# A change to a kernel

A Trainium2 kernel in raw Bass for eight cores. Each change is traced through the code before it is run; then its result is given, and at the end why.

## The inputs

From the reference program:

~~~python
kernel_name = 'mk_macaron_d1_jaxref_1024_ad44dd'
def setup_inputs(seed: int = 0):
    np.random.seed(seed)
    _w = jnp.asarray
    def _L0_attn_setup():
        import jax, jax.numpy as jnp
        import numpy as np
        EMBED_DIM = 1024
        NUM_HEADS = 16
        D_K = EMBED_DIM // NUM_HEADS
        MAX_LEN = 1024
        BATCH = 4
        SEQ = 1024
        key = jax.random.key(seed)
        ks = jax.random.split(key, 6)
        s = 1.0 / np.sqrt(EMBED_DIM)
        return {'x': jax.random.normal(ks[0], (BATCH, SEQ, EMBED_DIM), jnp.float32), 'Wq': jax.random.normal(ks[1], (EMBED_DIM, EMBED_DIM), jnp.float32) * s, 'bq': jnp.zeros((EMBED_DIM,), jnp.float32), 'Wk': jax.random.normal(ks[2], (EMBED_DIM, EMBED_DIM), jnp.float32) * s, 'bk': jnp.zeros((EMBED_DIM,), jnp.float32), 'Wv': jax.random.normal(ks[3], (EMBED_DIM, EMBED_DIM), jnp.float32) * s, 'bv': jnp.zeros((EMBED_DIM,), jnp.float32), 'Wo': jax.random.normal(ks[4], (EMBED_DIM, EMBED_DIM), jnp.float32) * s, 'bo': jnp.zeros((EMBED_DIM,), jnp.float32), 'rel_table': jax.random.normal(ks[5], (2 * MAX_LEN - 1, D_K), jnp.float32)}
    _L0_attn_in = _L0_attn_setup()
    def _L0_ffn_setup():
        import jax, jax.numpy as jnp
        import numpy as np
        DM = 1024
        NEXPERTS = 32
        EXPERTSETS = 4
        EXPERTSIZE = 32
        BATCH, SEQ = (4, 2048)
        key = jax.random.key(seed)
        k0, k1, k2, k3 = jax.random.split(key, 4)
        scale = 0.02
        x = jax.random.normal(k0, (BATCH, SEQ, DM), jnp.float32)
        controller = jax.random.normal(k1, (DM, NEXPERTS, EXPERTSETS), jnp.float32) * scale
        f1 = jax.random.normal(k2, (DM, NEXPERTS, EXPERTSETS, EXPERTSIZE), jnp.float32) * scale
        bias = jnp.zeros((NEXPERTS, EXPERTSETS, EXPERTSIZE), jnp.float32)
        f2 = jax.random.normal(k3, (NEXPERTS, EXPERTSETS, EXPERTSIZE, DM), jnp.float32) * scale
        return {'x': x, 'controller': controller, 'f1': f1, 'bias': bias, 'f2': f2}
    _L0_ffn_in = _L0_ffn_setup()
    _d = {
        "L0_attn_x": _L0_attn_in["x"],
        "L0_attn_Wq": _L0_attn_in["Wq"],
        "L0_attn_bq": _L0_attn_in["bq"],
        "L0_attn_Wk": _L0_attn_in["Wk"],
        "L0_attn_bk": _L0_attn_in["bk"],
        "L0_attn_Wv": _L0_attn_in["Wv"],
        "L0_attn_bv": _L0_attn_in["bv"],
        "L0_attn_Wo": _L0_attn_in["Wo"],
        "L0_attn_bo": _L0_attn_in["bo"],
        "L0_attn_rel_table": _L0_attn_in["rel_table"],
        "L0_ffn_controller": _L0_ffn_in["controller"],
        "L0_ffn_f1": _L0_ffn_in["f1"],
        "L0_ffn_bias": _L0_ffn_in["bias"],
        "L0_ffn_f2": _L0_ffn_in["f2"],
    }
    _x0 = _d["L0_attn_x"]
    _d["L0_attn_x"] = jax.random.normal(jax.random.fold_in(jax.random.key(seed), 1), (8, 2048, 1024), dtype=_x0.dtype)
    del _x0
    return _d
~~~

## The kernel

This version passes the check below. Parts that the changes do not touch are left out, as marked.

~~~python
import numpy as np
from contextlib import ExitStack
import concourse.bass as bass
import concourse.mybir as mybir
from concourse.bass_utils import run_bass_kernel_spmd
from concourse.ap import AP
F32 = mybir.dt.float32
AF = mybir.ActivationFunctionType
ALU = mybir.AluOpType
AX = mybir.AxisListType
S = 2048
DM = 1024
NPAIR = 8
NT = 16
NES = 128
TG = 32
FF = 32
NG = 64
QW = 2175
SCRW = 52736
class Bld:
    ENGS = ("sync", "gpsimd", "tensor", "vector", "scalar")
# ... lines 23 to 27 left out
        self.cnt = {}
    def sem(self, name):
        self.sems[name] = self.stack.enter_context(self.nc.semaphore(name))
        self.cnt[name] = 0
    def wait(self, eng, semname, val):
        if val is None or val <= 0:
            return
        s = self.sems[semname]
        self.th[eng].append(lambda e, s=s, v=val: e.wait_ge(s, v))
    def op(self, eng, fn, inc=None, n=1):
        if inc is None:
            self.th[eng].append(fn)
            return None
        self.cnt[inc] += n
        s = self.sems[inc]
        self.th[eng].append(lambda e, fn=fn, s=s, n=n: fn(e).then_inc(s, n))
        return self.cnt[inc]
    def dma(self, eng, out, in_, inc):
        return self.op(eng, lambda e, o=out, i=in_: e.dma_start(out=o, in_=i),
                       inc=inc, n=16)
def build_nc():
    nc = bass.Bass("TRN2", target_bir_lowering=False)
    x = nc.dram_tensor("x", [S, DM], F32, kind="ExternalInput").ap()
    wqt = nc.dram_tensor("wqt", [DM, DM], F32, kind="ExternalInput").ap()
    wkt = nc.dram_tensor("wkt", [DM, DM], F32, kind="ExternalInput").ap()
    wvt = nc.dram_tensor("wvt", [DM, DM], F32, kind="ExternalInput").ap()
    wot = nc.dram_tensor("wot", [DM, DM], F32, kind="ExternalInput").ap()
    bqs = nc.dram_tensor("bqs", [128, 8], F32, kind="ExternalInput").ap()
    bks = nc.dram_tensor("bks", [128, 8], F32, kind="ExternalInput").ap()
    bvrep = nc.dram_tensor("bvrep", [128, DM], F32, kind="ExternalInput").ap()
    borep = nc.dram_tensor("borep", [128, DM], F32, kind="ExternalInput").ap()
    gttd = nc.dram_tensor("gttd", [128, 2047], F32, kind="ExternalInput").ap()
    ctrlc = nc.dram_tensor("ctrlc", [128, 1024], F32, kind="ExternalInput").ap()
    f1p = nc.dram_tensor("f1p", [NES * FF, DM], F32, kind="ExternalInput").ap()
    f1bs = nc.dram_tensor("f1bs", [128, 32], F32, kind="ExternalInput").ap()
    f2r = nc.dram_tensor("f2r", [NES * FF, DM], F32, kind="ExternalInput").ap()
    identh = nc.dram_tensor("identh", [128, 128], F32, kind="ExternalInput").ap()
    maskh = nc.dram_tensor("maskh", [128, 128], F32, kind="ExternalInput").ap()
    tie4h = nc.dram_tensor("tie4h", [128, 128], F32, kind="ExternalInput").ap()
    out = nc.dram_tensor("out", [S, DM], F32, kind="ExternalOutput").ap()
    xs1 = nc.dram_tensor("xs1", [S, DM], F32).ap()
    xs2 = nc.dram_tensor("xs2", [S, DM], F32).ap()
    aofm = nc.dram_tensor("aofm", [DM, S], F32).ap()
    qsl = nc.dram_tensor("qsl", [3 * 256, QW], F32).ap()
    itb = nc.dram_tensor("itb", [NES * NG, DM], F32).ap()
    with ExitStack() as stack:
        SCR = stack.enter_context(nc.sbuf_tensor("SCR", [128, SCRW], F32))
        IDENT = stack.enter_context(nc.sbuf_tensor("IDENT", [128, 128], F32))
        TIE4 = stack.enter_context(nc.sbuf_tensor("TIE4", [128, 128], F32))
        EPS = stack.enter_context(nc.sbuf_tensor("EPS", [128, 1], F32))
        PS = stack.enter_context(nc.psum_tensor("PS", [128, 4096], F32))
        b = Bld(nc, stack)
        DMA_SEMS = ("ld", "sx", "so", "sp", "fba", "fbb", "fbc",
# ... lines 81 to 83 left out
                    "ysa", "ysb", "ysc", "ysd", "lxa", "lxb", "lxc", "lxd",
# ... lines 85 to 88 left out
        def barrier(eng):
            for s_ in DMA_SEMS + ("gm", "pe", "ac", "ve"):
                b.wait(eng, s_, b.cnt[s_])
        def scr(lo, hi, p0=0, p1=128):
            return SCR[p0:p1, lo:hi]
        BVR = 5120
        BQ = 7168
        BK = 7176
        STT = 7184
        XA = 7296
        HBASE = XA + 16384
        TAIL = HBASE + 16384
# ... lines 101 to 107 left out
        def ap(off, dims, p0=0, np_=128):
            return AP(SCR[:, :].tensor, p0 * SCRW + off, [[SCRW, np_]] + dims)
        def pap(off, dims, p0=0, np_=128):
            return AP(PS[:, :].tensor, PS[:, :].offset + p0 * 4096 + off,
                      [[4096, np_]] + dims)
        def wt(eng, *toks):
            for t in toks:
                if t is not None:
                    b.wait(eng, t[0], t[1])
        SEM = {"tensor": "pe", "scalar": "ac", "vector": "ve", "gpsimd": "gm"}
        def do(eng, fn, sig=True):
            if not sig:
                b.op(eng, fn)
                return None
            return (SEM[eng], b.op(eng, fn, inc=SEM[eng]))
        def dma(eng, out, in_, sem):
            return (sem, b.dma(eng, out, in_, sem))
        def mm(out, lhsT, rhs, start, stop, sig=False, tr=False):
            if tr:
                return do("tensor", lambda e: e.matmul(
                    out, lhsT, rhs, start=start, stop=stop,
                    is_transpose=True), sig)
            return do("tensor", lambda e: e.matmul(
                out, lhsT, rhs, start=start, stop=stop), sig)
        def emit_ln_tile(t, src, dst, ready, dst_free):
            SUM, SQ, MEAN, VAR, RSTD, SMALL = (STT, STT + 16, STT + 32,
                                               STT + 48, STT + 64, STT + 80)
            def st(base):
                return scr(base + t, base + t + 1)
            x_ap, h_ap = ap(src, [[1, 1024]]), ap(dst, [[1, 1024]])
            wt("scalar", ready, *dst_free)
            sq = do("scalar", lambda e: e.activation(
                h_ap, x_ap, AF.Square, accum_out=st(SQ)))
            wt("vector", ready)
            v = do("vector", lambda e: e.reduce_sum(st(SUM), x_ap, axis=AX.X))
            wt("vector", v)
            v = do("vector", lambda e: e.tensor_scalar(
                st(MEAN), st(SUM), 1.0 / DM, None, ALU.mult))
            wt("vector", v)
            v = do("vector", lambda e: e.tensor_tensor(
                st(SMALL), st(MEAN), st(MEAN), ALU.mult))
            wt("vector", v, sq)
            v = do("vector", lambda e: e.scalar_tensor_tensor(
                st(VAR), st(SQ), 1.0 / DM, st(SMALL), ALU.mult, ALU.subtract))
            wt("scalar", v)
            a = do("scalar", lambda e: e.activation(
                st(VAR), st(VAR), AF.Ln, bias=EPS[:, 0:1], scale=1.0))
            wt("scalar", a)
            a = do("scalar", lambda e: e.activation(
                st(RSTD), st(VAR), AF.Exp, scale=-0.5))
            wt("vector", a)
            return do("vector", lambda e: e.tensor_scalar(
                h_ap, x_ap, st(MEAN), st(RSTD), ALU.subtract, ALU.mult))
        def emit_ffn(src_hbm):
            PT, PRM, LG, BDM, BD, RM = 0, 2048, 4096, 4096, 4608, 4864
            D, H = XA, HBASE
            W1 = [TAIL + 2048 * i for i in range(4)]
            W2 = [TAIL + 2048 * i + 1024 for i in range(4)]
            ITS = (5120, TAIL + 8192, TAIL + 10240)
            CT, HFM = 5120, TAIL + 8192
            FB, MASK = TAIL + 12288, TAIL + 12320
            SUM, SQ, MEAN, VAR, RSTD, SMALL = (STT, STT + 16, STT + 32,
                                               STT + 48, STT + 64, STT + 80)
            for eng in Bld.ENGS:
                barrier(eng)
            ct_ld = dma("sync", ap(CT, [[1, 1024]]), ctrlc[:, :], "ld")
            LXS = ("lxa", "lxb", "lxc", "lxd")
            x_ld = []
            for ch in range(4):
                x_ld.append(dma(
                    "sync", ap(D + 4096 * ch, [[DM, 4], [1, DM]]),
                    AP(src_hbm.tensor, src_hbm.offset + 512 * DM * ch,
                       [[DM, 128], [128 * DM, 4], [1, DM]]), LXS[ch]))
            dma("sync", ap(FB, [[1, 32]]), f1bs[:, :], "ld")
            mk_ld = dma("sync", ap(MASK, [[1, 128]]), maskh[:, :], "ld")
            WSEM = ("fba", "fbb", "fbc", "fbd")
            w_ld = {}
            w_rd = {}
            def load_weights(c):
                if c >= 32:
                    return
                k = c % 4
                if c >= 4:
                    wt("sync", w_rd[c - 4])
                dma("sync", ap(W1[k], [[1, 1024]]),
                    f1p[128 * c:128 * (c + 1), :], WSEM[k])
                w_ld[c] = dma("sync", ap(W2[k], [[1, 1024]]),
                              f2r[128 * c:128 * (c + 1), :], WSEM[k])
            for c in range(4):
                load_weights(c)
            npair, pair_free = [0], [None, None, None]
            nsing, sing_free = [0], [(), ()]
            def next_pair():
                k = npair[0] % 3
                npair[0] += 1
                return k
            def next_single():
                k = nsing[0] % 2
                nsing[0] += 1
                return k
            zero = do("vector", lambda e: e.memset(ap(BD, [[1, 256]]), 0.0))
            sum_t, sq_t, h_t = {}, {}, {}
            def emit_sums(ch):
                wt("vector", x_ld[ch])
                sum_t[ch] = do("vector", lambda e: e.reduce_sum(
                    scr(SUM + 4 * ch, SUM + 4 * ch + 4),
                    ap(D + 4096 * ch, [[DM, 4], [1, DM]]), axis=AX.X))
                wt("scalar", x_ld[ch])
                for t in range(4 * ch, 4 * ch + 4):
                    sq_t[ch] = do("scalar", lambda e, t=t: e.activation(
                        ap(H + 1024 * t, [[1, 1024]]),
                        ap(D + 1024 * t, [[1, 1024]]), AF.Square,
                        accum_out=scr(SQ + t, SQ + t + 1)))
            def emit_h(ch):
                def st(base):
                    return scr(base + 4 * ch, base + 4 * ch + 4)
                wt("vector", sum_t[ch])
                v = do("vector", lambda e: e.tensor_scalar(
                    st(MEAN), st(SUM), 1.0 / DM, None, ALU.mult))
                wt("vector", v)
                v = do("vector", lambda e: e.tensor_tensor(
                    st(SMALL), st(MEAN), st(MEAN), ALU.mult))
                wt("vector", v, sq_t[ch])
                v = do("vector", lambda e: e.scalar_tensor_tensor(
                    st(VAR), st(SQ), 1.0 / DM, st(SMALL),
                    ALU.mult, ALU.subtract))
                wt("scalar", v)
                a = do("scalar", lambda e: e.activation(
                    st(VAR), st(VAR), AF.Ln, bias=EPS[:, 0:1], scale=1.0))
                wt("scalar", a)
                a = do("scalar", lambda e: e.activation(
                    st(RSTD), st(VAR), AF.Exp, scale=-0.5))
                wt("vector", a)
                for t in range(4 * ch, 4 * ch + 4):
                    h_t[t] = do("vector", lambda e, t=t: e.tensor_scalar(
                        ap(H + 1024 * t, [[1, 1024]]),
                        ap(D + 1024 * t, [[1, 1024]]),
                        scr(MEAN + t, MEAN + t + 1),
                        scr(RSTD + t, RSTD + t + 1),
                        ALU.subtract, ALU.mult))
            hfm_t, lg_t, prm_t, pt_t = {}, {}, {}, {}
            def emit_tr(ch):
                for t in range(4 * ch, 4 * ch + 4):
                    k = next_pair()
                    wt("tensor", h_t[t], pair_free[k])
                    for m in range(8):
                        tok = mm(PS[:, 1024 * k + 128 * m:
                                    1024 * k + 128 * (m + 1)],
                                 ap(H + 1024 * t + 128 * m, [[1, 128]]),
                                 IDENT[:, :], True, True, sig=(m == 7), tr=True)
                    dst = ap(HFM + 128 * (t % 4), [[512, 8], [1, 128]])
                    src = PS[:, 1024 * k:1024 * (k + 1)]
                    if t % 4 == 3:
                        wt("vector", tok, lg_t.get(ch - 1))
                        pair_free[k] = do("vector", lambda e, dst=dst, src=src:
                                          e.tensor_copy(dst, src))
                        hfm_t[t] = pair_free[k]
                    else:
                        wt("scalar", tok, lg_t.get(ch - 1))
                        pair_free[k] = do("scalar", lambda e, dst=dst, src=src:
                                          e.activation(dst, src, AF.Copy,
                                                       scale=1.0))
                        hfm_t[t] = pair_free[k]
            def emit_logits(ch):
                k = next_single()
                wt("tensor", ct_ld, *sing_free[k], hfm_t[4 * ch + 2],
                   hfm_t[4 * ch + 3])
                bank = 3072 + 512 * k
                for m in range(8):
                    lg_t[ch] = mm(PS[:, bank:bank + 512],
                                  ap(CT + 128 * m, [[1, 128]]),
                                  ap(HFM + 512 * m, [[1, 512]]),
                                  m == 0, m == 7, sig=(m == 7))
                wt("vector", lg_t[ch], prm_t.get(ch - 1))
                v = do("vector", lambda e: e.tensor_tensor(
                    ap(LG, [[1, 512]]), PS[:, bank:bank + 512],
                    AP(TIE4[:, :].tensor, 0, [[128, 128], [0, 4], [1, 128]]),
                    ALU.add))
                sing_free[k] = (v,)
                wt("vector", v)
                v = do("vector", lambda e: e.reduce_max(
                    ap(RM, [[1, 16]]), ap(LG, [[32, 16], [1, 32]]), axis=AX.X))
                wt("vector", v)
                prm_t[ch] = do("vector", lambda e: e.tensor_tensor(
                    ap(PRM + 512 * ch, [[32, 16], [1, 32]]),
                    ap(LG, [[32, 16], [1, 32]]), ap(RM, [[1, 16], [0, 32]]),
                    ALU.is_equal))
            def emit_pt(ch):
                k = next_single()
                bank = 3072 + 512 * k
                wt("tensor", prm_t[ch], *sing_free[k])
                for i in range(4):
                    tok = mm(PS[:, bank + 128 * i:bank + 128 * (i + 1)],
                             ap(PRM + 512 * ch + 128 * i, [[1, 128]]),
                             IDENT[:, :], True, True, sig=(i == 3), tr=True)
                wt("scalar", tok)
                pt_t[ch] = do("scalar", lambda e: e.activation(
                    ap(PT + 512 * ch, [[1, 512]]), PS[:, bank:bank + 512],
                    AF.Copy, scale=1.0))
                sing_free[k] = (pt_t[ch],)
            emit_sums(0)
            emit_sums(1)
            emit_h(0)
            for ch in range(4):
                emit_tr(ch)
                if ch + 2 < 4:
                    emit_sums(ch + 2)
                if ch + 1 < 4:
                    emit_h(ch + 1)
                if ch >= 1:
                    emit_pt(ch - 1)
                emit_logits(ch)
            emit_pt(3)
            bdm_t, bdm_free = {}, {}
            d_t = {}
            def emit_bdm(eg, t):
                i = 16 * eg + t
                if i == 0:
                    wt("vector", mk_ld, prm_t[3])
                wt("vector", pt_t[t // 4], bdm_free.get(i - 4))
                bdm_t[i] = do("vector", lambda e: e.tensor_tensor(
                    ap(BDM + 128 * (i % 4), [[32, 4], [1, 32]]),
                    ap(PT + 128 * t + 32 * eg, [[0, 4], [1, 32]]),
                    ap(MASK, [[32, 4], [1, 32]]), ALU.mult))
# ... lines 332 to 354 left out
            ITSEM = ("iwa", "iwb", "iwc")
# ... lines 356 to 442 left out
        def emit_combine(ffn, src_hbm, dst_hbm, IT, XT, per_tile=None):
            PRM = 2048
            NI, NX = len(IT), len(XT)
            ISEM = ("rga", "rgb", "rgc", "rgd", "rha", "rhb", "rhc", "rhd")
            XSEM = ("yxa", "yxb", "yxc", "yxd")
            SSEM = ("ysa", "ysb", "ysc", "ysd")
# ... lines 449 to 495 left out
        def emit_attn(ffn, in_hbm, src_hbm, dst_hbm):
            NEG = -3.0e38
            GT, AOT, BO2 = 0, 2048, 0
            PT = (3072, 4096)
            WQ, WK, WV = 6144, 46208, 47232
            SR = (XA, XA + 4096, XA + 8192)
            QT = XA + 12288
            KT = (TAIL + 2048, XA + 14336)
            VT = (TAIL + 4096, TAIL)
            QS = (TAIL + 8192, TAIL + 9472, TAIL + 10752)
            WO = TAIL + 2048
            AOF = HBASE
            XT = SR[2]
            MX, NM, ZZ, BQS = STT, STT + 16, STT + 32, STT + 96
            RZ, RB = TAIL + 12032, TAIL + 12160
            NIT = 16 * NPAIR
            BK_Q, BK_C, BK_T, BK_PV, BK_PJ = 0, 1024, 2048, 3072, 3584
            HX = (TAIL, TAIL + 1024)
            next_pair, pair_free = ffn["next_pair"], ffn["pair_free"]
            wt("sync", *ffn["last"])
            def load_w(src, off, p, sem):
                return dma("sync", ap(off, [[128, 8], [1, 128]]),
                           AP(src.tensor, 128 * p,
                              [[DM, 128], [128 * DM, 8], [1, 128]]), sem)
# ... lines 520 to 528 left out
            state = {"pj": None, "q": [None] * 4, "k": [None, None],
                     "v": [None, None], "wk": w_k, "wv": w_v, "wq": w_q}
            def proj_qk_piece(p, dst, woff, bof, scale, wtok, nb, part):
                if part == 0:
                    wt("tensor", wtok, state["pj"], h_tok[4 * nb + 2],
# ... lines 534 to 562 left out
            def pieces_k(p):
                for nb in range(4):
                    for part in range(4):
                        def piece(nb=nb, part=part):
                            tok = proj_qk_piece(p, KT[p % 2], WK, BK, 1.0,
                                                state["wk"], nb, part)
                            if tok:
                                state["k"][p % 2] = state["pj"]
                            if tok and nb == 3 and p + 1 < NPAIR:
                                wt("sync", tok)
                                state["wk"] = load_w(wkt, WK, p + 1, "wka")
                        yield piece
            def pieces_v(p):
                for c in range(NT):
                    def piece(c=c):
                        tok = proj_v_piece(p, c)
                        state["v"][p % 2] = state["pj"]
                        if c == NT - 1 and p + 1 < NPAIR:
                            wt("sync", tok)
                            state["wv"] = load_w(wvt, WV, p + 1, "wva")
                    yield piece
            def pieces_q(p, nbs):
                for nb in nbs:
                    for part in range(4):
                        def piece(nb=nb, part=part):
                            tok = proj_qk_piece(p, QT, WQ, BQS, 0.125, state["wq"],
                                                nb, part)
                            if tok:
                                state["q"][nb] = state["pj"]
                            if tok and nb == 3 and p + 1 < NPAIR:
                                wt("sync", tok)
                                state["wq"] = load_w(wqt, WQ, p + 1, "wqa")
                        yield piece
            def window(q):
                if q <= 7:
                    return 0, 1151 + 128 * q, 896 - 128 * q
                return 128 * q - 896, 3071 - 128 * q, 0
# ... lines 600 to 620 left out
            QSSEM = ("qwa", "qwb", "qwc")
# ... lines 622 to 665 left out
            def band(q):
                lo = max(0, 128 * (q - 8))
                hi = min(S, 128 * (q + 9))
                return lo, hi
            RDSEM = ("gra", "grb", "grc")
            def emit_rd(n):
                q = n % 16
                lo, hi = band(q)
                wt("gpsimd", *wr_tok[n])
                if n >= 3:
                    wt("gpsimd", t_done[n - 3])
                rd_tok[n] = dma(
                    "gpsimd",
                    ap(SR[n % 3] + lo, [[2048, 2], [1, hi - lo]]),
                    AP(qsl.tensor, (n % 3) * 256 * QW + 127 + lo,
                       [[QW - 1, 128], [128 * QW, 2], [1, hi - lo]]),
                    RDSEM[n % 3])
            c_free = [None, None]
            sc_tok = {}
            def sr(n, off, dims, h=None):
                if h is None:
                    return ap(SR[n % 3] + off, [[2048, 2]] + dims)
                return ap(SR[n % 3] + 2048 * h + off, dims)
# ... lines 689 to 723 left out
                def largest():
                    wt("vector", add)
                    return do("vector", lambda e: e.reduce_max(
                        ap(MX + 8 * (n % 2) + step, [[4, 2]]),
                        sr(n, j0, [[1, 512]]), axis=AX.X))
# ... lines 729 to 756 left out
            def emit_rz(n):
                wt("tensor", z_tok[n], pv_free[0], rz_tok[0])
                tok = mm(PS[:, BK_PV + 128:BK_PV + 256], ap(RB, [[1, 128]]),
                         IDENT[:, :], True, True, sig=True, tr=True)
                rz_ps[0] = tok
            def evict_rz():
                wt("scalar", rz_ps[0], pv_free[0])
                rz_tok[0] = do("scalar", lambda e: e.activation(
                    ap(RZ, [[1, 128]]), PS[:, BK_PV + 128:BK_PV + 256],
                    AF.Copy, scale=1.0))
# ... lines 767 to 769 left out
            def emit_t(n, g, h):
                if h == 0:
                    wt("tensor", t_free[0])
                wt("tensor", p_tok[(n, h)])
                tok = None
                for k in range(4):
                    for r in range(2):
                        tok = mm(PS[:, BK_T + 512 * r + 256 * h + 64 * k:
                                    BK_T + 512 * r + 256 * h + 64 * (k + 1)],
                                 ap(SR[n % 3] + 2048 * h + 512 * g + 128 * k,
                                    [[1, 128]], 64 * r, 64),
                                 IDENT[64 * r:64 * (r + 1),
                                       64 * r:64 * (r + 1)],
                                 True, True, sig=(h == 1 and k == 3 and r == 1),
                                 tr=True)
                if h == 1:
                    t_done[n] = tok
            def evict_t(n, g):
                tok = t_done[n]
                slot = g % 2
                eng = "vector" if g in (0, 3) else "scalar"
                wt(eng, tok, pt_free[slot])
                if eng == "vector":
                    t_free[0] = do("vector", lambda e: e.tensor_copy(
                        ap(PT[slot], [[1, 1024]]), PS[:, BK_T:BK_T + 1024]))
                else:
                    t_free[0] = do("scalar", lambda e: e.activation(
                        ap(PT[slot], [[1, 1024]]), PS[:, BK_T:BK_T + 1024],
                        AF.Copy, scale=1.0))
                pt_tok[(n, g)] = t_free[0]
            ao_tok = [None, None]
            last_ao = [None]
            def emit_pv(n, g):
                p, q = n // 16, n % 16
                wt("tensor", pt_tok[(n, g)], state["v"][p % 2])
                if g == 0:
                    wt("tensor", rz_tok[0])
                tok = None
                for k in range(4):
                    kc = 4 * g + k
                    for h in range(2):
                        tok = mm(pap(BK_PV, [[1, 128]], 64 * h, 64),
                                 ap(VT[p % 2] + 128 * kc + 64 * h, [[1, 64]]),
                                 ap(PT[g % 2] + 256 * h + 64 * k,
                                    [[512, 2], [1, 64]]),
                                 kc == 0, kc == 15,
                                 sig=(k == 3 and h == 1))
                pt_free[g % 2] = tok
                if g == 3:
                    slot = (n // 4) % 2
                    wt("vector", tok)
                    wt("vector", rz_tok[0])
                    if q % 4 == 0:
                        wt("vector", ao_tok[slot])
                    pv_free[0] = do("vector", lambda e: e.tensor_tensor(
                        ap(AOT + 512 * slot + 128 * (q % 4), [[1, 128]]),
                        PS[:, BK_PV:BK_PV + 128],
                        ap(RZ, [[1, 128]]), ALU.mult))
                    if q % 4 == 3:
                        wt("gpsimd", pv_free[0])
                        ao_tok[slot] = dma(
                            "gpsimd",
                            AP(aofm.tensor, 128 * p * S + 512 * (q // 4),
                               [[S, 128], [1, 512]]),
                            ap(AOT + 512 * slot, [[1, 512]]),
                            "aow" if slot == 0 else "aox")
                        last_ao[0] = ao_tok[slot]
# ... lines 837 to 840 left out
            def emit_h_tr(t):
# ... lines 842 to 853 left out
                if t % 4 == 3:
                    nb = t // 4
                    todo.extend(pk[4 * nb:4 * nb + 4] + pq[4 * nb:4 * nb + 4]
                                + pv[4 * nb:4 * nb + 4])
            def per_tile(t, src, y):
                if t >= 1:
                    emit_h_tr(t - 1)
                hx_t[t] = emit_ln_tile(t, src, HX[t % 2], y,
                                       (tr_t.get(t - 2),))
                for _ in range(3):
                    if todo:
                        todo.pop(0)()
                return (hx_t[t],)
# ... lines 867 to 881 left out
            queue = []
            for n in range(NIT):
# ... lines 884 to 893 left out
                for c in range(4):
# ... lines 895 to 934 left out
            wt("sync", ("pe", b.cnt["pe"]), ("ac", b.cnt["ac"]),
               ("ve", b.cnt["ve"]), ao_tok[0], ao_tok[1], *qs_free)
            aof_ld = []
            wo_ld = None
            for m in range(8):
                wo_ld = dma("sync", ap(WO + 1024 * m, [[1, 1024]]),
                            wot[128 * m:128 * (m + 1), :], "sx")
            bo_ld = dma("sync", ap(BO2, [[1, 1024]]), borep[:, :], "ld")
            aof_ld = None
            for m in range(8):
                aof_ld = dma("sync", ap(AOF + 2048 * m, [[1, 2048]]),
                             aofm[128 * m:128 * (m + 1), :], "lxa")
            xt_ld = [None] * NT
            st_tok = [None] * NT
            XSEM = ("xta", "xtb")
            SSEM = ("so", "sp")
            for t in range(2):
                xt_ld[t] = dma("sync", ap(XT + 1024 * t, [[1, 1024]]),
                               src_hbm[128 * t:128 * (t + 1), :], XSEM[t])
            o_free = [None, None]
            wt("tensor", wo_ld, aof_ld, ("ve", b.cnt["ve"]), ("ac", b.cnt["ac"]))
            wt("vector", bo_ld)
            for t in range(NT):
                ob = 1024 * (t % 2)
                wt("tensor", o_free[t % 2])
                tok = None
                for nb in range(2):
                    for m in range(8):
                        tok = mm(PS[:, ob + 512 * nb:ob + 512 * (nb + 1)],
                                 ap(AOF + 2048 * m + 128 * t, [[1, 128]]),
                                 ap(WO + 1024 * m + 512 * nb, [[1, 512]]),
                                 m == 0, m == 7, sig=(nb == 1 and m == 7))
                xo = XT + 1024 * (t % 2)
                wt("vector", tok, xt_ld[t])
                o_free[t % 2] = do("vector", lambda e, xo=xo, ob=ob: e.tensor_tensor(
                    ap(xo, [[1, 1024]]), PS[:, ob:ob + 1024],
                    ap(xo, [[1, 1024]]), ALU.add))
                wt("vector", o_free[t % 2])
                y = do("vector", lambda e, xo=xo: e.tensor_tensor(
                    ap(xo, [[1, 1024]]), ap(xo, [[1, 1024]]),
                    ap(BO2, [[1, 1024]]), ALU.add))
                wt("sync", y)
                st_tok[t] = dma("sync", dst_hbm[128 * t:128 * (t + 1), :],
                                ap(xo, [[1, 1024]]), SSEM[t % 2])
                if t + 2 < NT:
                    wt("sync", st_tok[t])
                    xt_ld[t + 2] = dma("sync", ap(xo, [[1, 1024]]),
                                       src_hbm[128 * (t + 2):128 * (t + 3), :],
                                       XSEM[t % 2])
        for eng in ("vector", "scalar", "tensor", "gpsimd"):
            b.wait(eng, "ld", consts_ld)
        ffn = emit_ffn(x)
        emit_attn(ffn, x, xs1, xs2)
        ffn = emit_ffn(xs2)
# ... lines 989 to 991 left out
        for s_ in ("so", "sp", "ysa", "ysb", "ysc", "ysd"):
            b.wait("sync", s_, b.cnt[s_])
        with nc.Block() as block:
            @block.sync
            def _(sync):
                for f in b.th["sync"]:
                    f(sync)
            @block.gpsimd
            def _(gpsimd):
                for f in b.th["gpsimd"]:
                    f(gpsimd)
            @block.tensor
            def _(tensor):
                for f in b.th["tensor"]:
                    f(tensor)
            @block.vector
            def _(vector):
                for f in b.th["vector"]:
                    f(vector)
            @block.scalar
            def _(scalar):
                for f in b.th["scalar"]:
                    f(scalar)
    return nc
def _host_prep(inputs):
# ... lines 1017 to 1037 left out
    g["tie4h"] = np.broadcast_to(np.tile(tie, 4), (128, 128))
# ... lines 1039 to 1049 left out
    return np.stack(outs, axis=0).astype(np.float32)
~~~

## The check

Each version is built for the chip and then run in the instruction-level simulator with its race detector on. The run must end, and the outputs must be finite and agree with the reference within bounds. A version can fail by a data race, a semaphore race, a deadlock, NaN or inf, wrong values, a read of memory that it has not written, or a refusal by the build. The simulator fills memory that was never written with NaN and refuses most reads of bytes that still belong to an earlier tile. The race detector takes semaphore waits and drains, with what follows from them, as order. Queue order serves between TensorE's matmuls and transposes, except in the row-tile case below; on another engine it does not order a compute instruction's write after an earlier compute instruction's read, whatever the distance. It also counts as data races, when nothing orders them, two engines on one PSUM bank and 32-partition quadrant, reads included; two matmuls from different row tiles of one tiling mode into one bank and quadrant; and two Pool instructions in which different Q7 cores both read or both write the same 16 partitions, the cores being counted from each operand's start partition. A wait on an engine's compute instruction covers its earlier compute instructions. Most reads of SBUF or PSUM bytes last written under another tensor's name are refused, padding included.

## Change 1, to the kernel above

~~~diff
--- before.py
+++ after.py
@@ -81,7 +81,7 @@
                     "fbd", "qwa", "qwb", "qwc", "gra", "grb", "grc",
                     "iwa", "iwb", "iwc", "xta", "xtb",
                     "aow", "aox", "yxa", "yxb", "yxc", "yxd",
-                    "ysa", "ysb", "ysc", "ysd", "lxa", "lxb", "lxc", "lxd",
+                    "ysa", "ysb", "ysc", "ysd", "lxa", "lxb", "lxc", "lxd", "wo", "af",
                     "rga", "rgb", "rgc", "rgd", "rha", "rhb", "rhc", "rhd",
                     "wka", "wva", "wqa")
         for s_ in DMA_SEMS + ("gm", "pe", "ac", "ve"):
@@ -158,28 +158,23 @@
             wt("vector", a)
             return do("vector", lambda e: e.tensor_scalar(
                 h_ap, x_ap, st(MEAN), st(RSTD), ALU.subtract, ALU.mult))
-        def emit_ffn(src_hbm):
+        def emit_ffn(src_hbm, attn=None, dst_hbm=None):
             PT, PRM, LG, BDM, BD, RM = 0, 2048, 4096, 4096, 4608, 4864
-            D, H = XA, HBASE
             W1 = [TAIL + 2048 * i for i in range(4)]
             W2 = [TAIL + 2048 * i + 1024 for i in range(4)]
             ITS = (5120, TAIL + 8192, TAIL + 10240)
-            CT, HFM = 5120, TAIL + 8192
             FB, MASK = TAIL + 12288, TAIL + 12320
             SUM, SQ, MEAN, VAR, RSTD, SMALL = (STT, STT + 16, STT + 32,
                                                STT + 48, STT + 64, STT + 80)
+            if attn is None:
+                D, H, G = XA, HBASE, 4
+                CT, HFM = 5120, TAIL + 8192
+            else:
+                D, H, G = HBASE, XA, 2
+                CT, HFM, BO = TAIL + 10240, TAIL + 8192, TAIL + 11264
+                XT = (TAIL, TAIL + 1024)
             for eng in Bld.ENGS:
                 barrier(eng)
-            ct_ld = dma("sync", ap(CT, [[1, 1024]]), ctrlc[:, :], "ld")
-            LXS = ("lxa", "lxb", "lxc", "lxd")
-            x_ld = []
-            for ch in range(4):
-                x_ld.append(dma(
-                    "sync", ap(D + 4096 * ch, [[DM, 4], [1, DM]]),
-                    AP(src_hbm.tensor, src_hbm.offset + 512 * DM * ch,
-                       [[DM, 128], [128 * DM, 4], [1, DM]]), LXS[ch]))
-            dma("sync", ap(FB, [[1, 32]]), f1bs[:, :], "ld")
-            mk_ld = dma("sync", ap(MASK, [[1, 128]]), maskh[:, :], "ld")
             WSEM = ("fba", "fbb", "fbc", "fbd")
             w_ld = {}
             w_rd = {}
@@ -193,8 +188,27 @@
                     f1p[128 * c:128 * (c + 1), :], WSEM[k])
                 w_ld[c] = dma("sync", ap(W2[k], [[1, 1024]]),
                               f2r[128 * c:128 * (c + 1), :], WSEM[k])
-            for c in range(4):
-                load_weights(c)
+            x_ld = []
+            if attn is None:
+                ct_ld = dma("sync", ap(CT, [[1, 1024]]), ctrlc[:, :], "ld")
+                LXS = ("lxa", "lxb", "lxc", "lxd")
+                for ch in range(4):
+                    x_ld.append(dma(
+                        "sync", ap(D + 4096 * ch, [[DM, 4], [1, DM]]),
+                        AP(src_hbm.tensor, src_hbm.offset + 512 * DM * ch,
+                           [[DM, 128], [128 * DM, 4], [1, DM]]), LXS[ch]))
+            else:
+                for t in range(2):
+                    x_ld.append(dma("sync", ap(XT[t], [[1, 1024]]),
+                                    src_hbm[128 * t:128 * (t + 1), :],
+                                    ("xta", "xtb")[t]))
+                bo_ld = dma("sync", ap(BO, [[1, 1024]]), borep[:, :], "sx")
+                ct_ld = dma("sync", ap(CT, [[1, 1024]]), ctrlc[:, :], "ld")
+            dma("sync", ap(FB, [[1, 32]]), f1bs[:, :], "ld")
+            mk_ld = dma("sync", ap(MASK, [[1, 128]]), maskh[:, :], "ld")
+            if attn is None:
+                for c in range(4):
+                    load_weights(c)
             npair, pair_free = [0], [None, None, None]
             nsing, sing_free = [0], [(), ()]
             def next_pair():
@@ -246,85 +260,129 @@
                         scr(RSTD + t, RSTD + t + 1),
                         ALU.subtract, ALU.mult))
             hfm_t, lg_t, prm_t, pt_t = {}, {}, {}, {}
-            def emit_tr(ch):
-                for t in range(4 * ch, 4 * ch + 4):
-                    k = next_pair()
-                    wt("tensor", h_t[t], pair_free[k])
-                    for m in range(8):
-                        tok = mm(PS[:, 1024 * k + 128 * m:
-                                    1024 * k + 128 * (m + 1)],
-                                 ap(H + 1024 * t + 128 * m, [[1, 128]]),
-                                 IDENT[:, :], True, True, sig=(m == 7), tr=True)
-                    dst = ap(HFM + 128 * (t % 4), [[512, 8], [1, 128]])
-                    src = PS[:, 1024 * k:1024 * (k + 1)]
-                    if t % 4 == 3:
-                        wt("vector", tok, lg_t.get(ch - 1))
-                        pair_free[k] = do("vector", lambda e, dst=dst, src=src:
-                                          e.tensor_copy(dst, src))
-                        hfm_t[t] = pair_free[k]
-                    else:
-                        wt("scalar", tok, lg_t.get(ch - 1))
-                        pair_free[k] = do("scalar", lambda e, dst=dst, src=src:
-                                          e.activation(dst, src, AF.Copy,
-                                                       scale=1.0))
-                        hfm_t[t] = pair_free[k]
+            def emit_tr(t):
+                k = next_pair()
+                wt("tensor", h_t[t], pair_free[k])
+                for m in range(8):
+                    tok = mm(PS[:, 1024 * k + 128 * m:
+                                1024 * k + 128 * (m + 1)],
+                             ap(H + 1024 * t + 128 * m, [[1, 128]]),
+                             IDENT[:, :], True, True, sig=(m == 7), tr=True)
+                dst = ap(HFM + 128 * (t % G), [[128 * G, 8], [1, 128]])
+                src = PS[:, 1024 * k:1024 * (k + 1)]
+                before = lg_t.get(t // G - 1)
+                if t % 4 == 3:
+                    wt("vector", tok, before)
+                    hfm_t[t] = do("vector", lambda e: e.tensor_copy(dst, src))
+                else:
+                    wt("scalar", tok, before)
+                    hfm_t[t] = do("scalar", lambda e: e.activation(
+                        dst, src, AF.Copy, scale=1.0))
+                pair_free[k] = hfm_t[t]
             def emit_logits(ch):
                 k = next_single()
-                wt("tensor", ct_ld, *sing_free[k], hfm_t[4 * ch + 2],
-                   hfm_t[4 * ch + 3])
-                bank = 3072 + 512 * k
+                wt("tensor", ct_ld, *sing_free[k],
+                   *(hfm_t[t] for t in range(G * ch, G * ch + G)))
+                bank, w = 3072 + 512 * k, 128 * G
                 for m in range(8):
-                    lg_t[ch] = mm(PS[:, bank:bank + 512],
+                    lg_t[ch] = mm(PS[:, bank:bank + w],
                                   ap(CT + 128 * m, [[1, 128]]),
-                                  ap(HFM + 512 * m, [[1, 512]]),
+                                  ap(HFM + w * m, [[1, w]]),
                                   m == 0, m == 7, sig=(m == 7))
                 wt("vector", lg_t[ch], prm_t.get(ch - 1))
                 v = do("vector", lambda e: e.tensor_tensor(
-                    ap(LG, [[1, 512]]), PS[:, bank:bank + 512],
-                    AP(TIE4[:, :].tensor, 0, [[128, 128], [0, 4], [1, 128]]),
+                    ap(LG, [[1, w]]), PS[:, bank:bank + w],
+                    AP(TIE4[:, :].tensor, 0, [[128, 128], [0, G], [1, 128]]),
                     ALU.add))
                 sing_free[k] = (v,)
                 wt("vector", v)
                 v = do("vector", lambda e: e.reduce_max(
-                    ap(RM, [[1, 16]]), ap(LG, [[32, 16], [1, 32]]), axis=AX.X))
+                    ap(RM, [[1, 4 * G]]), ap(LG, [[32, 4 * G], [1, 32]]),
+                    axis=AX.X))
                 wt("vector", v)
                 prm_t[ch] = do("vector", lambda e: e.tensor_tensor(
-                    ap(PRM + 512 * ch, [[32, 16], [1, 32]]),
-                    ap(LG, [[32, 16], [1, 32]]), ap(RM, [[1, 16], [0, 32]]),
-                    ALU.is_equal))
+                    ap(PRM + w * ch, [[32, 4 * G], [1, 32]]),
+                    ap(LG, [[32, 4 * G], [1, 32]]),
+                    ap(RM, [[1, 4 * G], [0, 32]]), ALU.is_equal))
             def emit_pt(ch):
                 k = next_single()
-                bank = 3072 + 512 * k
+                bank, w = 3072 + 512 * k, 128 * G
                 wt("tensor", prm_t[ch], *sing_free[k])
-                for i in range(4):
+                for i in range(G):
                     tok = mm(PS[:, bank + 128 * i:bank + 128 * (i + 1)],
-                             ap(PRM + 512 * ch + 128 * i, [[1, 128]]),
-                             IDENT[:, :], True, True, sig=(i == 3), tr=True)
+                             ap(PRM + w * ch + 128 * i, [[1, 128]]),
+                             IDENT[:, :], True, True, sig=(i == G - 1), tr=True)
                 wt("scalar", tok)
                 pt_t[ch] = do("scalar", lambda e: e.activation(
-                    ap(PT + 512 * ch, [[1, 512]]), PS[:, bank:bank + 512],
+                    ap(PT + w * ch, [[1, w]]), PS[:, bank:bank + w],
                     AF.Copy, scale=1.0))
                 sing_free[k] = (pt_t[ch],)
-            emit_sums(0)
-            emit_sums(1)
-            emit_h(0)
-            for ch in range(4):
-                emit_tr(ch)
-                if ch + 2 < 4:
-                    emit_sums(ch + 2)
-                if ch + 1 < 4:
-                    emit_h(ch + 1)
-                if ch >= 1:
-                    emit_pt(ch - 1)
-                emit_logits(ch)
-            emit_pt(3)
+            if attn is None:
+                emit_sums(0)
+                emit_sums(1)
+                emit_h(0)
+                for ch in range(4):
+                    for t in range(4 * ch, 4 * ch + 4):
+                        emit_tr(t)
+                    if ch + 2 < 4:
+                        emit_sums(ch + 2)
+                    if ch + 1 < 4:
+                        emit_h(ch + 1)
+                    if ch >= 1:
+                        emit_pt(ch - 1)
+                    emit_logits(ch)
+                emit_pt(3)
+            else:
+                WO, AOF = attn["wo"], attn["aof"]
+                st_tok = [None] * NT
+                def after(t):
+                    emit_tr(t)
+                    if t % 2 == 1:
+                        if t >= 3:
+                            emit_pt(t // 2 - 1)
+                        emit_logits(t // 2)
+                for t in range(NT):
+                    k = next_pair()
+                    wt("tensor", pair_free[k])
+                    for nb in range(2):
+                        for m in range(8):
+                            tok = mm(PS[:, 1024 * k + 512 * nb:
+                                        1024 * k + 512 * (nb + 1)],
+                                     ap(AOF + 2048 * m + 128 * t, [[1, 128]]),
+                                     ap(WO[m] + 512 * nb, [[1, 512]]),
+                                     m == 0, m == 7, sig=(nb == 1 and m == 7))
+                    xo = ap(XT[t % 2], [[1, 1024]])
+                    wt("vector", tok, x_ld[t], bo_ld)
+                    y = do("vector", lambda e, xo=xo, k=k: e.tensor_tensor(
+                        xo, PS[:, 1024 * k:1024 * (k + 1)], xo, ALU.add))
+                    pair_free[k] = y
+                    wt("vector", y)
+                    y = do("vector", lambda e, xo=xo: e.tensor_tensor(
+                        xo, xo, ap(BO, [[1, 1024]]), ALU.add))
+                    wt("sync", y)
+                    st_tok[t] = dma("sync", dst_hbm[128 * t:128 * (t + 1), :],
+                                    xo, ("so", "sp")[t % 2])
+                    h_t[t] = emit_ln_tile(t, XT[t % 2], H + 1024 * t, y, ())
+                    if t + 2 < NT:
+                        wt("sync", st_tok[t], h_t[t])
+                        x_ld.append(dma(
+                            "sync", xo, src_hbm[128 * (t + 2):128 * (t + 3), :],
+                            ("xta", "xtb")[t % 2]))
+                    if t >= 1:
+                        after(t - 1)
+                after(NT - 1)
+                emit_pt(NT // 2 - 1)
+            if attn is not None:
+                wt("sync", ("pe", b.cnt["pe"]), *st_tok[NT - 2:])
+                for c in range(4):
+                    load_weights(c)
             bdm_t, bdm_free = {}, {}
             d_t = {}
             def emit_bdm(eg, t):
                 i = 16 * eg + t
                 if i == 0:
-                    wt("vector", mk_ld, prm_t[3])
-                wt("vector", pt_t[t // 4], bdm_free.get(i - 4))
+                    wt("vector", mk_ld, prm_t[NT // G - 1])
+                wt("vector", pt_t[t // G], bdm_free.get(i - 4))
                 bdm_t[i] = do("vector", lambda e: e.tensor_tensor(
                     ap(BDM + 128 * (i % 4), [[32, 4], [1, 32]]),
                     ap(PT + 128 * t + 32 * eg, [[0, 4], [1, 32]]),
@@ -493,9 +551,9 @@
                 if per_tile is not None:
                     used[t] = per_tile(t, XT[t % NX], y)
             return [s_t[t] for t in range(NT - NX, NT)]
-        def emit_attn(ffn, in_hbm, src_hbm, dst_hbm):
+        def emit_attn(ffn, in_hbm, src_hbm):
             NEG = -3.0e38
-            GT, AOT, BO2 = 0, 2048, 0
+            GT, AOT = 0, 2048
             PT = (3072, 4096)
             WQ, WK, WV = 6144, 46208, 47232
             SR = (XA, XA + 4096, XA + 8192)
@@ -503,9 +561,9 @@
             KT = (TAIL + 2048, XA + 14336)
             VT = (TAIL + 4096, TAIL)
             QS = (TAIL + 8192, TAIL + 9472, TAIL + 10752)
-            WO = TAIL + 2048
+            WO = [TAIL + 2048 + 1024 * i for i in range(6)] + [5120, 6144]
             AOF = HBASE
-            XT = SR[2]
+            LAST = 16 * (NPAIR - 1)
             MX, NM, ZZ, BQS = STT, STT + 16, STT + 32, STT + 96
             RZ, RB = TAIL + 12032, TAIL + 12160
             NIT = 16 * NPAIR
@@ -798,7 +856,6 @@
                         AF.Copy, scale=1.0))
                 pt_tok[(n, g)] = t_free[0]
             ao_tok = [None, None]
-            last_ao = [None]
             def emit_pv(n, g):
                 p, q = n // 16, n % 16
                 wt("tensor", pt_tok[(n, g)], state["v"][p % 2])
@@ -819,13 +876,15 @@
                     slot = (n // 4) % 2
                     wt("vector", tok)
                     wt("vector", rz_tok[0])
-                    if q % 4 == 0:
+                    dst = AOT + 512 * slot + 128 * (q % 4)
+                    if n >= LAST:
+                        dst = AOF + 2048 * p + 128 * q
+                    elif q % 4 == 0:
                         wt("vector", ao_tok[slot])
                     pv_free[0] = do("vector", lambda e: e.tensor_tensor(
-                        ap(AOT + 512 * slot + 128 * (q % 4), [[1, 128]]),
-                        PS[:, BK_PV:BK_PV + 128],
+                        ap(dst, [[1, 128]]), PS[:, BK_PV:BK_PV + 128],
                         ap(RZ, [[1, 128]]), ALU.mult))
-                    if q % 4 == 3:
+                    if q % 4 == 3 and n < LAST:
                         wt("gpsimd", pv_free[0])
                         ao_tok[slot] = dma(
                             "gpsimd",
@@ -833,7 +892,6 @@
                                [[S, 128], [1, 512]]),
                             ap(AOT + 512 * slot, [[1, 512]]),
                             "aow" if slot == 0 else "aox")
-                        last_ao[0] = ao_tok[slot]
             hx_t, tr_t = {}, {}
             todo = []
             pk, pq, pv = (list(pieces_k(0)), list(pieces_q(0, range(4))),
@@ -879,6 +937,16 @@
                 for ci in range(4):
                     emit_qr(n, ci)()
                 emit_rd(n)
+            def prefetch(i):
+                if i == 0:
+                    wt("scalar", ("pe", b.cnt["pe"]), ("ve", b.cnt["ve"]),
+                       *ao_tok)
+                if i < 8:
+                    dma("scalar", ap(WO[i], [[1, 1024]]),
+                        wot[128 * i:128 * (i + 1), :], "wo")
+                if i < NPAIR - 1:
+                    dma("scalar", ap(AOF + 2048 * i, [[1, 2048]]),
+                        aofm[128 * i:128 * (i + 1), :], "af")
             queue = []
             for n in range(NIT):
                 p, q = n // 16, n % 16
@@ -891,6 +959,8 @@
                         queue += pieces_v(p + 1)
                         queue += pieces_q(p + 1, range(3))
                     done = 0
+                if n > LAST + 2:
+                    prefetch(n - LAST - 3)
                 for c in range(4):
                     tr = 4 * (n - 1) + c - 1
                     if tr >= 0:
@@ -932,60 +1002,12 @@
                 emit_t(NIT - 1, g, 1)
                 evict_t(NIT - 1, g)
                 emit_pv(NIT - 1, g)
-            wt("sync", ("pe", b.cnt["pe"]), ("ac", b.cnt["ac"]),
-               ("ve", b.cnt["ve"]), ao_tok[0], ao_tok[1], *qs_free)
-            aof_ld = []
-            wo_ld = None
-            for m in range(8):
-                wo_ld = dma("sync", ap(WO + 1024 * m, [[1, 1024]]),
-                            wot[128 * m:128 * (m + 1), :], "sx")
-            bo_ld = dma("sync", ap(BO2, [[1, 1024]]), borep[:, :], "ld")
-            aof_ld = None
-            for m in range(8):
-                aof_ld = dma("sync", ap(AOF + 2048 * m, [[1, 2048]]),
-                             aofm[128 * m:128 * (m + 1), :], "lxa")
-            xt_ld = [None] * NT
-            st_tok = [None] * NT
-            XSEM = ("xta", "xtb")
-            SSEM = ("so", "sp")
-            for t in range(2):
-                xt_ld[t] = dma("sync", ap(XT + 1024 * t, [[1, 1024]]),
-                               src_hbm[128 * t:128 * (t + 1), :], XSEM[t])
-            o_free = [None, None]
-            wt("tensor", wo_ld, aof_ld, ("ve", b.cnt["ve"]), ("ac", b.cnt["ac"]))
-            wt("vector", bo_ld)
-            for t in range(NT):
-                ob = 1024 * (t % 2)
-                wt("tensor", o_free[t % 2])
-                tok = None
-                for nb in range(2):
-                    for m in range(8):
-                        tok = mm(PS[:, ob + 512 * nb:ob + 512 * (nb + 1)],
-                                 ap(AOF + 2048 * m + 128 * t, [[1, 128]]),
-                                 ap(WO + 1024 * m + 512 * nb, [[1, 512]]),
-                                 m == 0, m == 7, sig=(nb == 1 and m == 7))
-                xo = XT + 1024 * (t % 2)
-                wt("vector", tok, xt_ld[t])
-                o_free[t % 2] = do("vector", lambda e, xo=xo, ob=ob: e.tensor_tensor(
-                    ap(xo, [[1, 1024]]), PS[:, ob:ob + 1024],
-                    ap(xo, [[1, 1024]]), ALU.add))
-                wt("vector", o_free[t % 2])
-                y = do("vector", lambda e, xo=xo: e.tensor_tensor(
-                    ap(xo, [[1, 1024]]), ap(xo, [[1, 1024]]),
-                    ap(BO2, [[1, 1024]]), ALU.add))
-                wt("sync", y)
-                st_tok[t] = dma("sync", dst_hbm[128 * t:128 * (t + 1), :],
-                                ap(xo, [[1, 1024]]), SSEM[t % 2])
-                if t + 2 < NT:
-                    wt("sync", st_tok[t])
-                    xt_ld[t + 2] = dma("sync", ap(xo, [[1, 1024]]),
-                                       src_hbm[128 * (t + 2):128 * (t + 3), :],
-                                       XSEM[t % 2])
+            return dict(wo=WO, aof=AOF)
         for eng in ("vector", "scalar", "tensor", "gpsimd"):
             b.wait(eng, "ld", consts_ld)
         ffn = emit_ffn(x)
-        emit_attn(ffn, x, xs1, xs2)
-        ffn = emit_ffn(xs2)
+        attn = emit_attn(ffn, x, xs1)
+        ffn = emit_ffn(xs1, attn, xs2)
         emit_combine(ffn, xs2, out,
                      [XA + 4096 * i for i in range(8)],
                      [TAIL + 1024 * i for i in range(4)])
~~~

### Trace

1. The hunks in order.
- `DMA_SEMS` gains "wo" and "af", so `barrier` waits on both.
- `emit_ffn` takes `attn`. Second call: D=HBASE, H=XA, G=2, CT=TAIL+10240, HFM=TAIL+8192, BO=TAIL+11264, XT=(TAIL, TAIL+1024).
- Second-call loads: XT on "xta"/"xtb", BO on "sx", CT/FB/MASK on "ld". The weight loads are deferred.
- `emit_tr`, `emit_logits` and `emit_pt` use width w=128·G. A new loop does the output projection, the store, the layer norm and the routing.
- `emit_bdm` indexes by G.
- `emit_attn`: WO becomes six slices from TAIL+2048, plus 5120 and 6144.
- `emit_pv` writes AOF directly for n ≥ LAST=112.
- `prefetch` issues WO and AOF loads from the scalar queue.
- The old projection tail is removed, and the calls change.

2. Addresses. XA=7296, HBASE=23680, TAIL=40064. No tensor grows. BO spans TAIL+11264..12288 and ends where FB starts. HFM is 8×256=2048 wide, TAIL+8192..10240, ending at CT. WO[0..5] spans 42112..48256, ending at HFM. WO[6] is 5120..6144 and WO[7] is 6144..7168, below BQ=7168. XT ends at TAIL+2048. H spans 7296..23680 and AOF 23680..40064. These ranges are disjoint, and PT, PRM, LG, BD and RM all lie below 5120.

3. Prefetch timing. `n > LAST + 2` gives i=0 at n=115, i=7 at n=122, and nothing issued for i=8..12. Do the WO loads overwrite live data? Pair p=7 uses KT[1]=XA+14336 and VT[1]=TAIL (40064..42112). WO[0..5] covers KT[0] (42112), VT[0] (44160), WK (46208) and WV (47232). WO[6] covers BVR, and WO[7] covers WQ. Pair 6 last reads VT[0] in `emit_pv` for n=111, emitted around n=112. The projections for pair 7 read the weights and BVR. `wt("scalar", ("pe", b.cnt["pe"]), ("ve", b.cnt["ve"]), *ao_tok)` at n=115 covers every signalled instruction emitted by then, and the earlier ones on those engines. `pieces_q(p + 1, range(3))` leaves block nb=3 for later. When that block and the queue drain is in the left-out loop lines. WQ is not overwritten until n=122. QS starts at 48256 and is untouched. Scalar evictions into KT[0] are not named in the wait, but later signalled matmuls consumed them through `state["k"]`.

4. AOF writes. For n=112, dst = AOF+2048·7+0 = 38016. For n=127 it is 39936..40064. The prefetch fills slices 0..6 only (`i < NPAIR - 1`), 23680..38016, so DMA and vector writes do not meet. Does anything still read HBASE? The readers of the transposed input are the projection pieces, whose lines are left out. The direct write follows `wt("vector", tok)` on a PV matmul of pair 7, which covers earlier TensorE work. The block nb=3 of pair 7's Q is the open point. The printed lines do not place it after these writes.

5. aofm reads. The last stores are at n=107 (slot 26%2=0, "aow") and n=111 (slot 1, "aox"). Each pair stores twice per slot, 14 stores per semaphore, so the tokens carry 224 if no other user exists. Both are emitted before n=115, and `*ao_tok` waits on the full counts. Earlier stores of a slot are chained by `wt("vector", ao_tok[slot])` at q%4==0. Rows 896..1023 of aofm are now neither written nor read. The scalar queue issues plain fp32 copies, which are legal on HWDGE.

6. Removed block. Its waits on pe, ac, ve, `ao_tok`, `qs_free`, `wo_ld` and `aof_ld` are replaced by `barrier(eng)` on all five engines. That barrier waits "wo" at 128, "af" at 112, "qwa".."qwc" and every engine count. The XT load onto VT[1] and the HFM, CT and BO writes onto QS, RZ and RB therefore follow attention. `wt("vector", bo_ld)` reappears in the loop. "sx" has one new DMA in this stage, so its wait is the full count.

7. "xta"/"xtb" and "so"/"sp". Load t+2 is issued after `wt("sync", st_tok[t], h_t[t])`. The token h_t[t] follows the vector wait on x_ld[t], and covers the scalar Square read through `wt("vector", v, sq)`. Only one DMA per semaphore is in flight. `x_ld.append` at trip t gives index t+2: t=0 gives 2, t=13 gives 15. The indices agree.

8. The "ld" semaphore. Let L be its count at the barrier. Three DMAs follow on the sync queue: CT (token L+16), FB (L+32) and MASK (L+48). No `wt("sync", ...)` stands between them, and none of these loads waits for the CT load to finish. `emit_logits(0)` does `wt("tensor", ct_ld, ...)`, a wait for L+16. Can increments other than CT's meet it? The Trainium skill, "DMA: Bandwidth & Descriptors", states that completion is not FIFO per issuing engine. It also states that when two DMAs in flight share a semaphore, the later one's completions can fill the count. So FB's 16 alone reach L+16.

9. Is CT covered another way? In the first call the same three loads share "ld", and that version passes, so the difference must be found in the lines. There the order is CT, four x loads on "lxa".."lxd", FB, MASK. TensorE waits for h_t, which follows x_ld, and those x loads were issued after CT on the same queue. In the second call of the new code the order is XT0, XT1, BO, CT, FB, MASK. The vector waits on x_ld[0], x_ld[1] and bo_ld concern DMAs issued before CT. The first `emit_logits(0)` is emitted in trip t=2 through `after(1)`. In that trip TensorE transposes for `after(1)` wait on h_t[1] and on `pair_free`. The pair sequence is proj0→0, proj1→1, tr0→2, proj2→0, tr1→1. So tr1 waits on y of trip 1, tied to x_ld[1]. hfm_t[0] and hfm_t[1] are scalar copies. hfm_t[1] is queued after the layer norm of tile 2, whose `wt("scalar", ready, ...)` follows x_ld[2]. That load was issued after CT, FB and MASK. The new code thus has a later same-queue DMA upstream of the CT read, as in the first call. By the skill page this is no guarantee on silicon in either call. The change does not weaken the order: the wait L+16 with two more DMAs on "ld" is unchanged in form. This step weakens the suspicion without closing it.

10. PSUM. Pairs use banks 0-1, 2-3 and 4-5, each reused after `pair_free[k]`. Singles use banks 6 and 7 with 256 columns, after `sing_free[k]`. HFM is rewritten after `before = lg_t.get(t // G - 1)`: tr(2) is emitted at trip 3, and lg_t[0] was set at trip 2. H tile t has no earlier reader after the barrier. The statistics columns are per t.

11. Hand-over. `wt("sync", ("pe", b.cnt["pe"]), *st_tok[NT - 2:])` precedes the W1/W2 loads over XT and WO. The last signalled matmul (`emit_pt(7)`) follows tr(15), which waited on h_t[15], so the vector reads of XT are covered. `prm_t[7]` and `pt_t[t // 2]` exist. PRM+256·ch keeps the token layout of 512·ch. D=HBASE is written in the left-out dispatch, after matmuls that follow the projection. The combine's IT list stays at XA, spanning both H and D. xs2 is reread there after stores on "so"/"sp", and the waits for those rereads are left out.

12. Weighing. No printed line gives a fault on every schedule. The possible faults, in order of meeting, are the WO and AOF overwrites against late pair-7 projection pieces, then the shared "ld" wait, then the xs2 rereads. The riskiest new access is the prefetch over KT[0], VT[0], the weights and HBASE. The i == 0 wait on pe, ve and `ao_tok` closes it for all work emitted by n=115. The forecast is a pass, with a data race as the main alternative.

Verdict before the run: it passes the check (chance of passing: 62 in 100).

### Result

The version failed with a semaphore race.

~~~text
SemaphoreRace: PE (I-27162) waits for semaphore $100 ld >= 144, which can be met by SP (I-1299) (incremented it to 144) and also by SP (I-1301) (incremented it to 176): on hardware the wait may pass after either.
~~~

## Trying a fix

Steps 8 and 9 found this and let it go. With L = 128, PE's `ct_ld` wait is 144, CT's increment (I-1299); I-1301, to 176, is by the arithmetic MASK, which nothing orders after CT or the wait. Waiting for `mk_ld`, 176 in the second call, counts CT, FB and MASK together, in both calls.

~~~diff
--- before.py
+++ after.py
@@ -282,5 +282,5 @@
             def emit_logits(ch):
                 k = next_single()
-                wt("tensor", ct_ld, *sing_free[k],
+                wt("tensor", mk_ld, *sing_free[k],
                    *(hfm_t[t] for t in range(G * ch, G * ch + G)))
                 bank, w = 3072 + 512 * k, 128 * G
~~~

All three loads must land before a wait for 176 passes, so no partial sum of their increments can stand for CT. All three are issued before any engine work they depend on, so no deadlock arises, and no space or count changes. The vector queue already waits for the same token. The remaining risk is a fault the first one hid: the prefetch over WQ or HBASE, or a left-out wait in dispatch or combine. Chance of passing: 79 in 100.

The patched version passed the check.

The run confirms that a wait for the total of "ld" clears the race; the patched version was not run on a chip. It mends the wait that the check judges, but it orders more than the fault needs. In the first call, where the old wait had passed, TensorE now waits for FB and MASK before the first logits, and so also for `x_ld[2]` and `x_ld[3]`, 16-engine loads issued ahead of MASK on the same queue. In the second call the first logits already followed `x_ld[2]`, issued after MASK, so the matmuls there gain no order that they lacked. The try's "which nothing orders after CT" holds for single increments on different DMA engines. On each engine MASK's increment does follow CT's writes, so the full count of MASK implies that CT has landed. The three loads do follow the engine work before the barrier; no deadlock arises because they wait for none that comes after it. A semaphore of its own for CT would have kept it. The same run shows no fault in the prefetch.

## Why change 1 failed

The rule is in the Trainium skill, "DMA: Bandwidth & Descriptors": each DMA engine adds its own 1, so with several DMAs in flight a mixture can fill a partial count. In the first call TensorE has already waited on `h_t`, behind `x_ld[0]`, a 128-partition load issued after CT; its strongly ordered increments follow CT's writes, which is likely what the checker credits. In the second call `x_ld[2]` covers the read, not the wait. The wait on its own proves nothing about CT, but the matmuls were still held until CT had landed, so no wrong data follows from this wait.

The trace in hindsight. Step 9's "The new code thus has a later same-queue DMA upstream of the CT read" is true of the read, but it reached `x_ld[2]` through `hfm_t[1]` without checking the order of the waits, and the check judges the "ld" wait itself. `emit_logits` emits that wait before those on `hfm_t`; TensorE then knows only `h_t[0]`, `h_t[1]` and `pair_free`, all tied to loads issued before CT. So "The change does not weaken the order" is false.

"No guarantee on silicon in either call" is also wrong: the strongly ordered increments of a later 16-engine load cover the CT read in both calls. Step 8's "FB's 16 alone reach L+16" misnames the danger, which is a mixture of increments from several loads. The other suspects of step 12, the prefetch overwrites and the xs2 rereads, stand unchanged in the patched version, which passed.

To carry over. Where DMA loads share a semaphore, check each wait for less than the count of all that may be in flight, at the point where it is issued. It is sound when the increments that it does not count are ordered after the wait or after the increments that it counts; in this kernel the first call also passes, where the engine had already waited on something that proves the wanted load landed. Otherwise raise the wait to the total, or give the load its own semaphore. Waits emitted after it may protect the read, but they do not clear the wait in this check.
